# A change to a kernel

A Trainium2 kernel in raw Bass. Each change is traced through the code before it is run; then its result is given, and at the end why.

## The inputs

From the reference program:

~~~python
kernel_name = 'mk_vit_tower_d2_tok_img1024_r4_640e9c'
~~~

The reference program's inputs, by name, type and shape:

~~~text
x: float32 [64, 3, 128, 128]
L0_tok_W1: float32 [768, 256]
L0_tok_b1: float32 [256]
L0_tok_W2: float32 [256, 256]
L0_tok_b2: float32 [256]
L0_attn_Wq: float32 [256, 1024]
L0_attn_Wk: float32 [256, 1024]
L0_attn_Wv: float32 [256, 1024]
L0_attn_Wo: float32 [1024, 256]
L0_ffn_sh_gate: float32 [256, 128]
L0_ffn_sh_up: float32 [256, 128]
L0_ffn_sh_down: float32 [128, 256]
L0_ffn_r_gate: float32 [7, 256, 128]
L0_ffn_r_up: float32 [7, 256, 128]
L0_ffn_r_down: float32 [7, 128, 256]
L0_ffn_w_r: float32 [256, 7]
L0_ffn_b_r: float32 [7]
L0_ffn_routing_bias: float32 [7]
L1_attn_wq: float32 [256, 64]
L1_attn_bq: float32 [64]
L1_attn_wqc: float32 [64, 128]
L1_attn_bqc: float32 [128]
L1_attn_wqr: float32 [256, 128]
L1_attn_bqr: float32 [128]
L1_attn_wkv: float32 [256, 64]
L1_attn_bkv: float32 [64]
L1_attn_wkr: float32 [256, 128]
L1_attn_bkr: float32 [128]
L1_attn_wkc: float32 [64, 128]
L1_attn_bkc: float32 [128]
L1_attn_wv: float32 [64, 256]
L1_attn_bv: float32 [256]
L1_attn_wo: float32 [256, 256]
L1_attn_bo: float32 [256]
L1_ffn_router_weight: float32 [16, 256]
L1_ffn_router_bias: float32 [16]
L1_ffn_w_gate: float32 [16, 128, 256]
L1_ffn_w_up: float32 [16, 128, 256]
L1_ffn_w_down: float32 [16, 256, 128]
~~~

## The kernel

This version passes the check below. Parts that the changes do not touch are left out, as marked.

~~~python
import math
from dataclasses import dataclass
from contextlib import ExitStack
import numpy as np
import concourse.bass as bass
from concourse import mybir
F32 = mybir.dt.float32
F32R = mybir.dt.float32r
BF16 = mybir.dt.bfloat16
ALU = mybir.AluOpType
ACT = mybir.ActivationFunctionType
AX = mybir.AxisListType
P = 128
# ... lines 14 to 16 left out
SEQ = 64
# ... lines 18 to 20 left out
BLOCKS = TOKENS // P
CH = TILE // P
# ... lines 23 to 32 left out
HB0 = QKV0 // P
INNER = 128
WCOLS = 2 * D + D
# ... lines 36 to 41 stand in the diff
CHUNKS0 = ((0, 8), (8, 24), (24, 32))
MOVES0 = (("weights", 0), ("scatter", 0), ("scatter", 1), ("scatter", 2), ("gather", 0), ("gather", 1))
OWN_FROM0 = 1
PAUSE0 = 3
CHUNKS = ((0, 8), (8, 20), (24, 32))
# ... lines 47 to 50 left out
GROUPS, GROUP_K, TOP_K = 4, 2, 4
# ... lines 52 to 67 left out
def row_statistics(dve, core, st, stats, step, block, count):
    for c in range(count):
        last = dve.bn_stats(st[:, c, :], core.h[:, bass.ds(block + c, 1), :].rearrange("p a n -> p (a n)"))
# ... lines 71 to 73 left out
        last = dve.bn_aggr(st[:, c, 0:2], st[:, c, :])
    last.then_inc(stats, 1)
    dve.wait_ge(stats, 3 * step + 2)
    dve.tensor_scalar(core.mv[:, bass.ds(block, count), :], st[:, :, 0:2], 1.0, None, ALU.mult).then_inc(stats, 1)
# ... lines 78 to 83 left out
    _, values = nc.values_load_multi_w_load_instructions(two, engines=(mybir.EngineType.PE,), min_val=0, max_val=most)
    return values
class Core:
# ... lines 87 to 89 left out
        sb = self.sb
        self.h = sb(ctx, "h", [P, BLOCKS, D])
        self.mv = sb(ctx, "mv", [P, BLOCKS, 2])
        self.var_eps, self.rstd = sb(ctx, "var_eps", [P, BLOCKS]), sb(ctx, "rstd", [P, BLOCKS])
# ... lines 94 to 104 left out
        self.norm = Norm(self)
    def sb(self, ctx, name, shape, dt=F32):
        return ctx.enter_context(self.nc.sbuf_tensor(name, shape, dt))
    def ps(self, ctx, name, shape):
        return ctx.enter_context(self.nc.psum_tensor(name, shape, F32))
    def sem(self, name):
        if self.early is None:
            return self.ctx.enter_context(self.nc.semaphore(name))
        self.spent.append(self.early.enter_context(self.nc.semaphore(name)))
        return self.spent[-1]
# ... lines 115 to 118 left out
def patch_phase(core, stages, w_qk):
    nc, d = core.nc, core.dram
    with ExitStack() as ctx:
        sb = lambda name, shape, dt=F32: core.sb(ctx, "pa_" + name, shape, dt)
        sem = lambda name: core.sem("pa_" + name)
# ... lines 124 to 126 left out
        b1, b2, earlier = sb("b1", [P, KD]), sb("b2", [P, D]), sb("earlier", [P, P])
# ... lines 128 to 141 left out
        norm = core.norm
# ... lines 143 to 164 left out
        def _(act_e):
# ... lines 166 to 182 left out
            def pair(t2, last=False):
                for u in range(2):
# ... lines 185 to 189 left out
                    for m in range(KD):
                        done = act_e.activation(act[:, m, :], p_hid[u][:, m, :], ACT.Silu, bias=b1[:, m:m + 1])
                    done.then_inc(silu, 1)
# ... lines 193 to 198 left out
        def _(dve):
            for k in range(KP):
                dve.wait_ge(first_hi, k + 1)
                dve.tensor_tensor(w1[1][:, k, :], w1_in[:, k, :], w1[0][:, k, :].bitcast(F32), ALU.subtract)
                dve.tensor_tensor(xs[0][1][:, k, :], x[0][:, k, :], xs[0][0][:, k, :].bitcast(F32), ALU.subtract).then_inc(first_lo, 1)
            dve.wait_ge(w_hi, 1)
            dve.tensor_tensor(w2[1][:], w2_in[:], w2[0][:].bitcast(F32), ALU.subtract).then_inc(w_split, 1)
            def x_low(u, t):
                dve.wait_ge(x_hi, t)
                dve.tensor_tensor(xs[u][1][:], x[u][:], xs[u][0][:].bitcast(F32), ALU.subtract).then_inc(x_lo, 1)
# ... lines 209 to 217 left out
            def pair(t2, last=False):
                for u in range(2):
# ... lines 220 to 223 left out
                    dve.tensor_tensor(acts[1][:], act[:], acts[0][:].bitcast(F32), ALU.subtract).then_inc(act_lo, 1)
# ... lines 225 to 272 left out
class Norm:
    SPLIT = BLOCKS - 2 * CH
    EARLY, LATE = (0, SPLIT), (SPLIT, BLOCKS)
    def __init__(self, core):
        self.core = core
        self.eps_done, self.root_done, self.inverted, self.last_stats = (
            core.sem(f"norm_{n}") for n in ("eps", "root", "rstd", "last_stats"))
# ... lines 280 to 283 left out
    def root(self, act, blocks):
        part = self.core.var_eps[:, blocks[0]:blocks[1]]
        self.roots += 1
        act.wait_ge(self.eps_done, self.roots)
        act.activation(part, part, ACT.Sqrt).then_inc(self.root_done, 1)
    def invert(self, dve, blocks):
# ... lines 290 to 292 left out
        dve.reciprocal(self.core.rstd[:, cols], self.core.var_eps[:, cols]).then_inc(self.inverted, 1)
# ... lines 294 to 297 left out
    def last_tiles(self, dve, st, count=2):
# ... lines 299 to 306 left out
        last = dve.tensor_scalar(xn[:, c, 0:D], core.h[:, block, :].rearrange("p a n -> p (a n)"),
                                 core.mv[:, block, 0:1].rearrange("p a n -> p (a n)"), core.rstd[:, block],
                                 ALU.subtract, ALU.mult)
# ... lines 310 to 317 left out
        self.eng, self.sem, self.n = eng, sem, 0
# ... lines 319 to 331 left out
class Pairs:
    def __init__(self, chunks, rooms):
        own = lambda c: [("own", c, j) for j in range((chunks[c][1] - chunks[c][0]) // 2)]
        self.order = own(0) + own(1)
# ... lines 336 to 341 left out
        self.is_own = [kind == "own" for kind, _, _ in self.order]
        self.owns = [sum(self.is_own[:i]) for i in range(len(self.order))]
# ... lines 344 to 348 left out
        self.last_own = [max(i for i, pair in enumerate(self.order) if pair[:2] == ("own", c)) for c in range(len(chunks))]
# ... lines 350 to 353 left out
        at = step - stage
        i = at if at < self.first_move else at - PAUSE0
        return [i] if 0 <= i < len(self.order) and self.at(i) == at else []
def shared_phase(core, experts, width, top_k, chunks, moves, combine_step, next_w, row_of, weight):
# ... lines 358 to 360 left out
    counts = [high - low for low, high in chunks]
    rooms = [most_blocks(count * P, top_k, real) for count in counts]
    count, room = max(counts), max(rooms)
    plan = Pairs(chunks, rooms)
# ... lines 365 to 367 left out
    with ExitStack() as ctx:
        sb = lambda n, shape, dt=F32: core.sb(ctx, name + n, shape, dt)
        sem = lambda n: core.sem(name + n)
# ... lines 371 to 379 left out
        comb_, scores_, vals_, above_, equal_, rank_, sel_, restart_ = (
            sb(n, [P, count, width]) for n in ("comb", "scores", "vals", "above", "equal", "rank", "sel", "restart"))
        restart_e_ = {n: sb(f"restart_e{n}", [P, width, n]) for n in sorted(set(counts))}
        inc_, slot_ = sb("inc", [P, width * count]), rank_[:].rearrange("p b e -> p (b e)")
        sel_bf_ = sb("sel_bf", [P, width * count], BF16)
        top_, tally_ = sb("top", [P, count, 8]), sb("tally", [P, count])
# ... lines 386 to 393 left out
        p_lg = p_small[:, 0:2 * width]
        p_rank_, p_tot_ = (p_small[:, at:at + width * count] for at in (2 * width, 2 * width + width * count))
        norm = core.norm
        consts, w_first, w_here = sem("consts"), sem("w_first"), sem("w_here")
        xn_done, turned, xt_hi, xt_lo, projected = (sem(n) for n in ("xn_done", "turned", "xt_hi_done", "xt_lo_done", "projected"))
        logits, biased, sig, route, sel_ready, ranked, routed, known = (
            sem(n) for n in ("logits", "biased", "sig", "route", "sel_ready", "ranked", "routed", "known"))
# ... lines 401 to 408 left out
        burst, pace, chosen_in = (10, 99, 1), (1, 1, 2), 5
        def own_rows(n):
            return core.xn0[:, n, 0:D] if n < CH else xn[:, n - CH, :]
# ... lines 412 to 440 left out
        def _(pool):
# ... lines 442 to 460 left out
            def gather(c):
# ... lines 462 to 464 left out
                for i in range(STORES):
                    pool.wait_ge(y_stored[i], 16 * sum(x % STORES == i for x in range(plan.moves_in[c])))
                for g, (of, first) in enumerate(groups):
# ... lines 468 to 471 left out
                    for n in range(2):
                        for k in range(top_k):
                            pool.indirect_dma_start(out=yg[g % RING][:, n * top_k + k, :], out_offset=None,
                                                    in_=d["results0"][c][0:rooms[c] * P],
                                                    in_offset=bass.IndirectOffsetOnAxis(ap=row_of[:, first + n, k:k + 1], axis=0),
                                                    bounds_check=rooms[c] * P - 1, oob_is_err=False).then_inc(gathered[g % RING], 16)
# ... lines 478 to 485 left out
        def _(act):
# ... lines 487 to 510 left out
            for s in range(total):
# ... lines 512 to 522 left out
                for c in range(len(chunks)):
                    if s == plan.own_end[c] + 1:
                        act.wait_ge(biased, c + 1)
                        act.activation(scores_[:, 0:counts[c]], comb_[:, 0:counts[c]], ACT.Sigmoid).then_inc(sig, 1)
            norm.root(act, norm.EARLY)
        @block.vector
        def _(dve):
            then = Chain(dve, route)
            flat = lambda a: a.rearrange("p b e -> p (b e)")
            def normalise_pair(i):
                n = own_block(i)
                for m in (n, n + 1):
                    last = dve.tensor_scalar(own_rows(m), core.h[:, m, :], core.mv[:, m, 0:1], core.rstd[:, m:m + 1],
                                             ALU.subtract, ALU.mult)
                last.then_inc(xn_done, 1)
            def turned_low(i):
                dve.wait_ge(xt_hi, i + 1)
                dve.tensor_tensor(xt[1][i % 2][:], p_xt[i % 2][:], xt[0][i % 2][:].bitcast(F32), ALU.subtract).then_inc(xt_lo, 1)
            def take_logits(i):
                at = 2 * plan.order[i][2]
                dve.wait_ge(projected, i + 1)
                dve.tensor_tensor(comb_[:, at:at + 2, :], p_lg.rearrange("p (b e) -> p b e", e=width),
                                  bias[0][:].rearrange("p (b e) -> p b e", b=1).broadcast_to([P, 2, width]), ALU.add).then_inc(logits, 1)
            def hidden_values(i):
# ... lines 547 to 549 left out
                dve.tensor_tensor(gated[h % 2][:], gated[h % 2][:], up, ALU.mult).then_inc(valued, 1)
            def hidden_low(i):
                h = i
                dve.wait_ge(hid_hi, h + 1)
                dve.tensor_tensor(hid[1][h % 2][:], p_ht[:, 0:2 * P], hid[0][h % 2][:].bitcast(F32), ALU.subtract).then_inc(hid_lo, 1)
# ... lines 555 to 563 left out
            def routing(c):
                comb, scores, vals, above, equal, rank, sel, restart = rows_of(c)
                count, restart_e, placed = counts[c], restart_e_[counts[c]][:], equal
                low, high = chunks[c]
                wide, choices = [P, count, width], [P, count, top_k, width]
                top, tally = top_[:, 0:count], tally_[:, 0:count]
                inc, slot, p_rank, p_tot = (of_expert(part, c) for part in (inc_, slot_, p_rank_, p_tot_))
# ... lines 571 to 575 left out
                dve.wait_ge(logits, plan.owns[plan.last_own[c]] + 1)
                dve.tensor_tensor(comb, comb, bias[1][:].rearrange("p (c n) -> p c n", c=1).broadcast_to(wide), ALU.add).then_inc(biased, 1)
                yield
                dve.wait_ge(sig, c + 1)
# ... lines 580 to 594 left out
                dve.tensor_copy(of_expert(sel_bf_, c), sel.rearrange("p b e -> p e b")).then_inc(sel_ready, 1)
# ... lines 596 to 613 left out
                dve.tensor_scalar(row_of[:, low:high, :], top[:, :, 0:top_k], -1.0, None, ALU.add).then_inc(routed, 1)
# ... lines 615 to 661 left out
            pending = None
            for s in range(total):
# ... lines 664 to 688 left out
                for c in range(len(chunks)):
                    if s == plan.own_end[c] + 1:
                        pending = routing(c)
# ... lines 692 to 701 left out
        def _(pe):
# ... lines 703 to 708 left out
            def turn_pair(i):
                if plan.is_own[i]:
                    if plan.owns[i] >= CH // 2:
                        pe.wait_ge(xn_done, plan.owns[i] - CH // 2 + 1)
# ... lines 713 to 723 left out
            def project(i):
                pe.wait_ge(xt_lo, i + 1)
                of_block = lambda k, b: [part[i % 2][:, (2 * k + b) * P:(2 * k + b + 1) * P] for part in xt]
                if plan.is_own[i]:
                    o = plan.owns[i]
                    if o >= 1:
                        pe.wait_ge(logits, o)
                    if plan.order[i][1] > 0:
                        pe.wait_ge(routed, plan.order[i][1])
# ... lines 733 to 757 left out
            def down_product(i):
                h = i
                pe.wait_ge(hid_lo, h + 1)
                if i >= 2:
                    j = i - 2
                    if plan.is_own[j]:
                        pe.wait_ge(y_added, plan.owns[j] + 1)
# ... lines 765 to 771 left out
            def count_rows(c):
                chosen = slice(0, width * counts[c])
                pe.wait_ge(sel_ready, c + 1)
                pe.matmul(p_rank_[:, chosen], core.before_bf[:], sel_bf_[:, chosen], start=True, stop=True)
                pe.matmul(p_tot_[:, chosen], core.ones_bf[:], sel_bf_[:, chosen], start=True, stop=True).then_inc(ranked, 1)
# ... lines 777 to 791 left out
    stores = [(y_stored[i], 16 * sum(x % STORES == i for x in range(len(plan.of_move)))) for i in range(STORES)]
    return Late(d["results0"][-1][0:rooms[-1] * P], rooms[-1] * P, chunks[-1], top_k, row_of, weight, stores)
class Flow:
    def __init__(self, chunks, rooms, dense):
        self.dense_own = len(chunks)
        self.dense = list(range(*dense, 2))
# ... lines 798 to 803 stand in the diff
                self.order += [("sorted", c, j)]
                if late and j >= OWN_FROM:
                    self.order += late[j - OWN_FROM:j - OWN_FROM + 1]
        self.order += [("dense", d, 0) for d in range(1, len(self.dense))]
        self.is_own = [kind == "own" for kind, _, _ in self.order]
        self.is_sorted = [kind == "sorted" for kind, _, _ in self.order]
        before = lambda flags: [sum(flags[:i]) for i in range(len(flags))]
        self.owns, self.moves = before(self.is_own), before(self.is_sorted)
        self.results = before([not own for own in self.is_own])
        self.of_move = [i for i, moved in enumerate(self.is_sorted) if moved]
        self.of_dense = [i for i, item in enumerate(self.order) if item[0] == "dense"]
        self.moves_in = [sum(self.order[i][1] <= c for i in self.of_move) for c in range(len(chunks))]
        self.last_own = [max(i for i, item in enumerate(self.order) if item[:2] == ("own", c)) for c in range(len(spans))]
        self.units = [(i, j) for i, item in enumerate(self.order) for j in range(E1 if item[0] == "dense" else 1)]
        self.first_unit = [self.units.index((i, 0)) for i in range(len(self.order))]
        self.last_unit = [self.first_unit[i] + (E1 - 1 if item[0] == "dense" else 0) for i, item in enumerate(self.order)]
        self.hiddens = before([not self.is_own[i] for i, _ in self.units])
        self.turn_at = [-1 if i < 2 else self.first_unit[i - 1] + 1 if self.order[i - 1][0] == "dense" else self.last_unit[i - 2]
# ... lines 822 to 827 stand in the diff
        return self.units[step] if 0 <= step < len(self.units) else None
    def hidden(self, step):
        unit = self.unit(step)
        return unit if unit is not None and not self.is_own[unit[0]] else None
# ... lines 832 to 834 left out
def sorted_phase(core, experts, chunks, dense, moves, combine_step, out):
    nc, d = core.nc, core.dram
    name = "e1_"
    top_k, at_member = TOP_K, experts // GROUPS
    counts = [high - low for low, high in chunks]
    rooms = [most_blocks(n * P, top_k, experts) for n in counts]
# ... lines 841 to 847 stand in the diff
        sem = lambda n: core.sem(name + n)
        w = [sb("w_hi", [P, experts * WCOLS], F32R), sb("w_lo", [P, experts * WCOLS], F32R)]
# ... lines 850 to 853 left out
        gated = [sb(f"gated{i}", [P, 2, INNER]) for i in range(2)]
        hid = [[sb(f"hid_{part}{i}", [P, 2 * P], F32R) for i in range(2)] for part in ("hi", "lo")]
# ... lines 856 to 863 stand in the diff
        restart_l = [sb(f"restart_l{c}", [P, experts, n]) for c, n in enumerate(counts)]
        pick_ = [sb(f"pick{i}", [P, count, GROUPS]) for i in range(4)]
        wins, kept_ = sb("wins", [P, BLOCKS, GROUPS]), sb("kept", [P, count, GROUPS])
        sel_bf_ = sb("sel_bf", [P, experts * count], BF16)
        top_, tally_ = sb("top", [P, count, 8]), sb("tally", [P, count])
        nblk, cum, base, ones = (sb(n, [P, experts]) for n in ("nblk", "cum", "base", "ones"))
# ... lines 870 to 872 left out
        list_f = sb("list_f", [1, room])
        list_at = [sb(f"list_at{c}", [1, rooms[c]], mybir.dt.int32) for c in range(len(chunks))]
        st = sb("st", [P, CH, DVE_BN])
        p_xt, p_gu, p_y = ([core.ps(ctx, name + f"p_{n}{i}", [P, TILE]) for i in range(2)] for n in ("xt", "gu", "y"))
# ... lines 877 to 885 stand in the diff
        silu, valued, hid_turned, hid_hi, hid_lo, down, y_out = (
            sem(n) for n in ("silu", "valued", "hid_turned", "hid_hi_done", "hid_lo_done", "down", "y_out"))
# ... lines 888 to 892 left out
        def own_rows(n):
            return core.xn0[:, n, :] if n < CH else xn[:, n - CH, :]
        def first_block(i):
            kind, c, j = flow.order[i]
            if kind == "dense":
                return flow.dense[c]
            return (dense if c == flow.dense_own else chunks[c])[0] + 2 * j
# ... lines 900 to 904 left out
        def _(sp):
# ... lines 906 to 909 left out
            def load(x):
                _, c, j = flow.order[flow.of_move[x]]
                if j == 0:
                    sp.wait_ge(scattered[c], 16 * counts[c] * top_k)
# ... lines 914 to 931 left out
            sent, done = 0, 0
# ... lines 933 to 948 left out
            sp.wait_ge(stored, 16 * (len(entries) + len(flow.dense)))
        @block.gpsimd
        def _(pool):
# ... lines 952 to 957 left out
            pool.wait_ge(consts, GROUPS)
            pool.memset(restart[:, :, 0:1], 0.0)
# ... lines 960 to 965 stand in the diff
                    for k in range(top_k):
                        pool.indirect_dma_start(out=d["rows"][c][0:rooms[c] * P],
                                                out_offset=bass.IndirectOffsetOnAxis(ap=row_of[:, n, k:k + 1], axis=0),
                                                in_=own_rows(n), in_offset=None, bounds_check=rooms[c] * P - 1,
                                                oob_is_err=False).then_inc(scattered[c], 16)
            def gather(c):
                if c == 0:
                    for sent in range(sum(low < CH + top_k * RING for low, _ in chunks)):
                        pool.wait_ge(scattered[sent], 16 * counts[sent] * top_k)
                for i in range(STORES):
                    pool.wait_ge(y_stored[i], 16 * sum(x % STORES == i for x in range(flow.moves_in[c])))
                for g, (of, n) in enumerate(entries):
# ... lines 978 to 981 left out
                    for k in range(top_k):
                        pool.indirect_dma_start(out=yg[g % RING][:, k, :], out_offset=None,
                                                in_=d["results"][c][0:rooms[c] * P],
                                                in_offset=bass.IndirectOffsetOnAxis(ap=row_of[:, n, k:k + 1], axis=0),
                                                bounds_check=rooms[c] * P - 1, oob_is_err=False).then_inc(gathered[g % RING], 16)
# ... lines 987 to 992 left out
        def _(act):
            def turned_high(i):
                act.wait_ge(turned, i + 1)
                if i >= 2:
                    act.wait_ge(projected, flow.last_unit[i - 2] + 1)
# ... lines 998 to 1011 left out
            def result(u):
                h, i = flow.hiddens[u], flow.units[u][0]
                kind, at, _ = flow.order[i]
# ... lines 1015 to 1027 left out
            for s in range(total):
                if flow.hidden(s):
                    gate(s)
                for i in flow.turns(s):
                    turned_high(i)
                if flow.hidden(s - 1):
                    hidden_high(s - 1)
                if flow.hidden(s - 2) and flow.is_last(flow.units[s - 2]):
                    result(s - 2)
# ... lines 1037 to 1046 stand in the diff
            flat = lambda a: a.rearrange("p b e -> p (b e)")
            def normalise_pair(i):
                n = first_block(i)
                for m in (n, n + 1):
                    last = dve.tensor_scalar(own_rows(m), core.h[:, m, :], core.mv[:, m, 0:1], core.rstd[:, m:m + 1],
                                             ALU.subtract, ALU.mult)
                last.then_inc(xn_done, 1)
            def turned_low(i):
                dve.wait_ge(xt_hi, i + 1)
# ... lines 1056 to 1064 stand in the diff
                h = flow.hiddens[u]
                kind, at, _ = flow.order[i]
                dve.wait_ge(silu, h + 1)
                up = p_gu[h % 2][:].rearrange("p (b n) -> p b n", n=2 * INNER)[:, :, INNER:2 * INNER]
                if kind == "sorted":
                    dve.tensor_tensor(gated[h % 2][:], gated[h % 2][:], up, ALU.mult).then_inc(valued, 1)
# ... lines 1071 to 1075 left out
            def hidden_low(u):
                h = flow.hiddens[u]
                dve.wait_ge(hid_hi, h + 1)
                dve.tensor_tensor(hid[1][h % 2][:], p_ht[:, 0:2 * P], hid[0][h % 2][:].bitcast(F32), ALU.subtract).then_inc(hid_lo, 1)
            def chosen(low, high, comb, scores, signal):
                count = high - low
                wide = [P, count, experts]
                vals, above, equal, rank, sel = (part[:, 0:count] for part in (vals_, above_, equal_, rank_, sel_))
                pick, kept = [part[:, 0:count] for part in pick_], kept_[:, 0:count]
                top, tally = top_[:, 0:count], tally_[:, 0:count]
# ... lines 1086 to 1133 left out
                if signal is not None:
                    dve.tensor_copy(of_list(sel_bf_, count), sel.rearrange("p b e -> p e b")).then_inc(signal, 1)
                then(dve.tensor_tensor(comb, sel, scores, ALU.mult))
                yield
                then(dve.tensor_reduce(tally, comb, AX.X, ALU.add))
                then(dve.tensor_scalar(tally, tally, 1e-20, None, ALU.add))
                then(dve.reciprocal(tally, tally))
                then(dve.tensor_tensor(comb, comb, of_block(tally), ALU.mult))
                yield
            def of_list(part, count):
# ... lines 1144 to 1174 stand in the diff
                then(last)
                dve.tensor_scalar(row_of[:, low:high, :], top[:, :, 0:top_k], -1.0, None, ALU.add).then_inc(routed, 1)
                yield
                far = work[0:1, 0:rooms[c] * experts].rearrange("p (j e) -> p j e", e=experts)
                upto = cum[0:1].rearrange("p (j e) -> p j e", j=1).broadcast_to([1, rooms[c], experts])
                here = core.steps[0:1, 0:rooms[c]].rearrange("p (j e) -> p j e", e=1).broadcast_to([1, rooms[c], experts])
# ... lines 1181 to 1204 left out
            def add_dense(i):
                n = first_block(i)
                dve.wait_ge(y_out, flow.results[i] + 1)
                dve.tensor_tensor(core.h[:, n:n + 2, :], core.h[:, n:n + 2, :], y_dense[:], ALU.add).then_inc(dense_added, 1)
            dve.tensor_scalar(starts[:], core.steps[:, 0:count], float(P), None, ALU.mult)
# ... lines 1210 to 1252 stand in the diff
                for g in range(len(entries)):
                    if combine_at[g] == s:
                        combine(g)
# ... lines 1256 to 1259 left out
        def _(pe):
            columns = {}
            def find_lists(i):
# ... lines 1263 to 1265 left out
                columns[i] = both_values(nc, list_at[c][0:1, 2 * j:2 * j + 2], (experts - 1) * WCOLS)
            def turn_pair(i):
                kind = flow.order[i][0]
                if kind == "sorted":
                    x = flow.moves[i]
# ... lines 1271 to 1278 stand in the diff
                for k in range(KD):
                    for b in range(2):
                        last = pe.transpose(p_xt[i % 2][:, (2 * k + b) * P:(2 * k + b + 1) * P], rows[b][:, k * P:(k + 1) * P], core.ident[:])
# ... lines 1282 to 1284 left out
            def weights(i, j, b, at, n):
                if flow.order[i][0] == "dense":
                    at = j * WCOLS + at
                    return [part[:, at:at + n] for part in w]
# ... lines 1289 to 1300 stand in the diff
                                        start=k == 0, stop=k == KD - 1)
                last.then_inc(projected, 1)
            def project(u):
                i, j = flow.units[u]
# ... lines 1305 to 1307 left out
                if h == 0:
                    pe.wait_ge(w_here, 16 * 2 * (experts // 4))
# ... lines 1310 to 1332 left out
                                    weights(i, j, b, AT_DOWN, D), start=j == 0 and b == 0, stop=flow.is_last((i, j)) and b == 1, skip=True)
                last.then_inc(down, 1)
# ... lines 1335 to 1340 stand in the diff
                turn_pair(i)
            for s in range(total):
                if flow.hidden(s):
                    project(s)
                elif flow.unit(s):
                    router_logits(flow.units[s][0])
                for i in flow.turns(s):
                    turn_pair(i)
                if flow.unit(s + 1) and flow.is_sorted[flow.units[s + 1][0]]:
                    find_lists(flow.units[s + 1][0])
                if flow.hidden(s - 1):
                    turn_hidden(s - 1)
# ... lines 1353 to 1359 stand in the diff
        self.full, self.free, self.order, self.base, self.absent = full, free, order, base, absent
    def before(self, t, place):
        bank = self.order[place]
        same = lambda places: sum(self.order[n] == bank for n in places)
# ... lines 1364 to 1379 left out
def split_pieces(pool, w_in, w, src, pieces, here, done):
    for n in range(pieces):
        if n >= 2:
            pool.wait_ge(done, 2 * n - 2)
# ... lines 1384 to 1387 left out
def split_piece(pool, w_in, w, n, here, done):
    cols = slice(n * PIECE, (n + 1) * PIECE)
    pool.wait_ge(here[n % 2], 16 * (n // 2) + 16)
    pool.tensor_copy(w[0][:, cols], w_in[n % 2][:]).then_inc(done, 1)
    pool.wait_ge(done, 2 * n + 1)
    pool.tensor_tensor(w[1][:, cols], w_in[n % 2][:], w[0][:, cols].bitcast(F32), ALU.subtract).then_inc(done, 1)
def attention0_phase(core, w_in, w_qk):
    nc, d = core.nc, core.dram
    nb = HB0
    with ExitStack() as ctx:
        sb = lambda n, shape, dt=F32: core.sb(ctx, "a0_" + n, shape, dt)
        sem = lambda n: core.sem("a0_" + n)
# ... lines 1400 to 1412 left out
        norm = core.norm
# ... lines 1414 to 1417 left out
        xn_done, turned, xt_hi, xt_lo, residual = (sem(n) for n in ("xn_done", "turned", "xt_hi_done", "xt_lo_done", "residual"))
# ... lines 1419 to 1452 left out
        def _(pool):
# ... lines 1454 to 1458 left out
            def split_expert(e):
# ... lines 1460 to 1464 left out
                pool.tensor_tensor(e_lo[:], e_in, e_hi.bitcast(F32), ALU.subtract).then_inc(e_split, 1)
# ... lines 1466 to 1483 left out
        def _(act):
# ... lines 1485 to 1492 left out
            def exp(g, c):
                act.wait_ge(s_out, g + 1)
                act.activation(s[c][:], s[c][:], ACT.Exp, scale=1.0 / math.sqrt(DK0)).then_inc(exp_done, 1)
# ... lines 1496 to 1527 left out
        def _(dve):
            def shift(g, c):
                scores = p_s[:].rearrange("p a (r k) -> p (a r) k", k=SEQ)
                masks = core.mask[:].rearrange("p (r k) -> p r k", r=1).broadcast_to([P, 2 * PAIRS, SEQ])
                dve.wait_ge(s_mm, g + 1)
                dve.tensor_tensor(row_groups(s[c]), scores, masks, ALU.add).then_inc(masked, 1)
# ... lines 1534 to 1536 left out
                dve.tensor_tensor(row_groups(s[c]), row_groups(s[c]), per_row(mx), ALU.subtract).then_inc(s_out, 1)
            def softmax(g, c):
# ... lines 1539 to 1544 left out
                dve.tensor_tensor(row_groups(s[c]), row_groups(s[c]), per_row(total), ALU.mult).then_inc(p_done, 1)
# ... lines 1546 to 1559 left out
            def body(t, last=False):
                dve.wait_ge(xt_hi, t + 1)
                dve.tensor_tensor(flat3(xt[1]), flat3(p_o), flat3(xt[0]).bitcast(F32), ALU.subtract).then_inc(xt_lo, 1)
# ... lines 1563 to 1573 left out
                if not last:
                    hold(dve, residual, t + 1)
                    normalise(dve, core, xn, t + 1).then_inc(xn_done, 1)
# ... lines 1577 to 1613 left out
        def _(pe):
# ... lines 1615 to 1632 left out
            def scores(t, g, c):
# ... lines 1634 to 1718 left out
def attention1_phase(core, w, late):
    nc, d = core.nc, core.dram
    with ExitStack() as ctx:
        sb = lambda n, shape, dt=F32: core.sb(ctx, "a1_" + n, shape, dt)
        sem = lambda n: core.sem("a1_" + n)
# ... lines 1724 to 1744 left out
        norm = core.norm
        c_in, zeros, kc_ready = sem("c_in"), sem("zeros"), sem("kc_bias_done")
        late_in, late_half, late_added = sem("late_in"), sem("late_half"), sem("late_added")
        xn_done, turned, xt_hi, xt_lo, residual = (sem(n) for n in ("xn_done", "turned", "xt_hi_done", "xt_lo_done", "residual"))
# ... lines 1749 to 1763 left out
        def _(pool):
            for part in vz:
                done = pool.memset(part[:], 0.0)
# ... lines 1767 to 1786 left out
            def pair(t2, last=False):
                for u in range(2):
# ... lines 1789 to 1791 left out
                    few = late.chunk[0] + CH * u if is_first(t2) else None
# ... lines 1793 to 1818 left out
        def _(act):
# ... lines 1820 to 1831 left out
            def queries_keys(n, u):
# ... lines 1833 to 1835 left out
                for head in range(2):
                    done = act.activation(kz[u][:, 1, :, head, :], by_image(rope[2][:]), ACT.Gelu, scale=head_mask[:, head:head + 1])
# ... lines 1838 to 1841 left out
                for head in range(2):
                    done = act.activation(kz[u][:, 0, :, head, :], by_image(p_j[:, 0, :]), ACT.Gelu,
                                          scale=head_mask[:, head:head + 1], bias=kc_bias[:, head:head + 1])
                done.then_inc(j.free[0], 1)
            def values_out(n, u):
                for i, place in enumerate(V):
                    bank = j.order[place]
                    j.wait_full(act, n, place)
                    for head in range(2):
                        rows, cols = slice(SEQ * head, SEQ * (head + 1)), slice(head * DK1, (head + 1) * DK1)
                        done = act.copy(vz[u][rows, 2 * i:2 * i + 2, :, cols],
# ... lines 1853 to 1860 left out
            def output_high(g):
                act.wait_ge(o_mm, g + 1)
                at_least(act, w_mm, g)
                for b in range(KD):
                    done = act.activation(ot[0][:, b], p_o[:, b * P:(b + 1) * P], ACT.Identity, bias=bias[:, 7 + b:8 + b])
# ... lines 1866 to 1907 left out
        def _(dve):
# ... lines 1909 to 1924 left out
            def shift(g, c):
                scores = p_s[:].rearrange("p a (r k) -> p (a r) k", k=SEQ)
# ... lines 1927 to 1935 left out
            def output_low(g):
                dve.wait_ge(ot_hi, g + 1)
                for b in range(KD):
                    done = dve.scalar_tensor_tensor(ot[1][:, b], p_o[:, b * P:(b + 1) * P], bias[:, 7 + b:8 + b],
# ... lines 1940 to 1993 left out
            def add_late():
                low, high = late.chunk
# ... lines 1996 to 2021 left out
        def _(pe):
# ... lines 2023 to 2052 left out
            def scores(n, u, g, c):
# ... lines 2054 to 2145 left out
def pack_attention0(wq, wk, wv, wo):
    qk = np.stack([rows_to_blocks(w).reshape(P, KD, HB0, P) for w in (wq, wk)], axis=1)
    parts = [qk.transpose(0, 3, 1, 2, 4).reshape(P, -1), rows_to_blocks(wv).reshape(P, -1), rows_to_blocks(wo).reshape(P, -1)]
    flat = np.concatenate(parts, axis=1)
# ... lines 2150 to 2159 left out
def pack_attention1(w):
# ... lines 2161 to 2166 left out
    flat = np.concatenate(parts, axis=1)
    flat = np.concatenate([flat, np.zeros((P, 4096 - flat.shape[1]), np.float32)], axis=1)
# ... lines 2169 to 2177 left out
    wait, apart = ((14, 1.9), (5, 1.9), (4, 2.2))[c]
    return wait + math.ceil(apart * (entry + 1))
def combine0(c, entry):
    wait, apart = ((8, 1.9), (5, 1.9))[c]
# ... lines 2182 to 2184 left out
        core = Core(nc, ctx, dram)
# ... lines 2186 to 2201 left out
def kernel(**inputs):
# ... lines 2203 to 2228 left out
    at = np.arange(SEQ)
# ... lines 2230 to 2234 left out
    rooms = [most_blocks((high - low) * P, 2, E0 - 1) * P for low, high in CHUNKS0]
    dram["rows0"] = [nc.dram_tensor(f"rows0_{c}", (rows, D), F32).ap() for c, rows in enumerate(rooms)]
    dram["results0"] = [nc.dram_tensor(f"results0_{c}", (rows, D), F32).ap() for c, rows in enumerate(rooms)]
    rooms = [most_blocks((high - low) * P, TOP_K, E1) * P for low, high in CHUNKS]
    dram["rows"] = [nc.dram_tensor(f"rows{c}", (rows, D), F32).ap() for c, rows in enumerate(rooms)]
# ... lines 2240 to 2244 left out
~~~

## The check

Each version is built for the chip and then run in the instruction-level simulator with its race detector on. The run must end, and the outputs must be finite and agree with the reference within bounds. A version can fail by a data race, a semaphore race, a deadlock, NaN or inf, wrong values, a read of memory that it has not written, or a refusal by the build. The simulator fills memory that was never written with NaN and refuses most reads of bytes that still belong to an earlier tile.

## Change 1, to the kernel above

~~~diff
--- before.py
+++ after.py
@@ -36,6 +36,7 @@
 AT_DOWN = 2 * D
 RING = 3
 OWN_FROM = 2
+FRONT_PIECES = 3
 def most_blocks(tokens, top_k, experts):
     full = (tokens * top_k - experts) // P + experts
     return full + full % 2
@@ -798,6 +799,7 @@
         spans = list(chunks) + [dense]
         own = lambda c: [("own", c, j) for j in range((spans[c][1] - spans[c][0]) // 2)]
         self.order = own(0) + own(self.dense_own) + own(1) + [("dense", 0, 0)]
+        self.front = len(self.order) - 1
         for c in range(len(chunks)):
             late = own(c + 2) if c + 2 < len(chunks) else []
             for j in range(rooms[c] // 2):
@@ -822,6 +824,28 @@
                         for i in range(len(self.order))]
         self.turn_at[self.of_move[0]] = self.first_unit[self.of_move[0]] - 1
         self.chunk_end = [self.last_unit[max(i for i in self.of_move if self.order[i][1] == c)] for c in range(len(chunks))]
+        self.plan, self.chosen_at = self.routing_plan([high - low for low, high in spans])
+    def routing_plan(self, counts):
+        dense_first = self.first_unit[self.of_dense[0]]
+        chosen_pieces = [10 + math.ceil(count / 6) for count in counts]
+        left = [[c, chosen_pieces[c] + (1 if c == self.dense_own else 8)] for c in (0, self.dense_own, *range(1, self.dense_own))]
+        done, chosen_at, plan = [0] * len(counts), {}, []
+        for s in range(len(self.units) + 5):
+            now, budget = [], FRONT_PIECES if s < dense_first else 1
+            while left:
+                c, pieces = left[0]
+                due = s == dense_first - 1 and self.dense_own in [of for of, _ in left]
+                due = due or s < dense_first and chosen_pieces[c] - 1 <= done[c] <= chosen_pieces[c]
+                if s < self.last_unit[self.last_own[c]] or budget <= 0 and not due:
+                    break
+                now.append(c)
+                done[c], budget = done[c] + 1, budget - 1
+                if done[c] == chosen_pieces[c] - 1:
+                    chosen_at[c] = s
+                if done[c] == pieces:
+                    left.pop(0)
+            plan.append(now)
+        return plan, chosen_at
     def turns(self, step):
         return [i for i, at in enumerate(self.turn_at) if at == step]
     def unit(self, step):
@@ -841,7 +865,7 @@
     flow = Flow(chunks, rooms, dense)
     total = len(flow.units) + 5
     entries = [(c, n) for c, chunk in enumerate(chunks) for n in range(*chunk)]
-    count, room, few = max(counts), max(rooms), dense[1] - dense[0]
+    count, room = max(counts), max(rooms)
     LOADS, STORES = 4, 2
     with ExitStack() as ctx:
         sb = lambda n, shape, dt=F32: core.sb(ctx, name + n, shape, dt)
@@ -856,8 +880,10 @@
         y = [sb(f"y{i}", [P, 2, D]) for i in range(STORES)]
         y_dense = sb("y_dense", [P, 2, D])
         yg = [xn[:, top_k * i:top_k * (i + 1), :] for i in range(RING)]
-        comb_, scores_, rank_, restart = (sb(n, [P, count, experts]) for n in ("comb", "scores", "rank", "restart"))
-        comb_dense, scores_dense = (sb(n, [P, few, experts]) for n in ("comb_dense", "scores_dense"))
+        rank_, restart = (sb(n, [P, count, experts]) for n in ("rank", "restart"))
+        combs, scores_of = ([sb(f"{n}{c}", [P, high - low, experts]) for c, (low, high) in enumerate(list(chunks) + [dense])]
+                            for n in ("comb", "scores"))
+        comb_dense = combs[flow.dense_own]
         work = sb("work", [P, max(4 * count * experts, experts * room)])
         vals_, above_, equal_, sel_ = (
             work[:, i * count * experts:(i + 1) * count * experts].rearrange("p (b e) -> p b e", e=experts) for i in range(4))
@@ -877,9 +903,9 @@
         p_ht, p_small = core.ps(ctx, name + "p_ht", [P, TILE]), core.ps(ctx, name + "p_small", [P, TILE])
         p_lg = p_small[:, 0:2 * experts]
         p_rank_, p_tot_ = (p_small[:, at:at + experts * count] for at in (2 * experts, 2 * experts + experts * count))
-        chosen_in = [10 + math.ceil(n / 6) for n in counts]
         norm = core.norm
         consts, w_here = sem("consts"), sem("w_here")
+        xn_early, counted = sem("xn_early"), sem("counted")
         xn_done, turned, xt_hi, xt_lo, projected = (sem(n) for n in ("xn_done", "turned", "xt_hi_done", "xt_lo_done", "projected"))
         logits, sig, route, sel_ready, ranked, routed, known = (
             sem(n) for n in ("logits", "sig", "route", "sel_ready", "ranked", "routed", "known"))
@@ -960,6 +986,12 @@
             for part in restart_l:
                 last = pool.memset(part[:, :, 0:1], 0.0)
             last.then_inc(consts, 1)
+            for i in range(CH // 2, flow.front):
+                n = first_block(i)
+                for m in (n, n + 1):
+                    last = pool.tensor_scalar(own_rows(m), core.h[:, m, :], core.mv[:, m, 0:1], core.rstd[:, m:m + 1],
+                                              ALU.subtract, ALU.mult)
+                last.then_inc(xn_early, 1)
             def scatter(c):
                 pool.wait_ge(routed, c + 1)
                 for n in range(*chunks[c]):
@@ -1037,10 +1069,9 @@
                 for c in sigmoids:
                     if s == flow.last_unit[flow.last_own[c]]:
                         act.wait_ge(logits, flow.owns[flow.last_own[c]] + 1)
-                        scores, comb = (scores_dense, comb_dense) if c == flow.dense_own else (scores_[:, 0:counts[c]], comb_[:, 0:counts[c]])
-                        act.activation(scores[:], comb[:], ACT.Sigmoid).then_inc(sig, 1)
-                        if c == 1:
-                            norm.root(act, norm.LATE)
+                        act.activation(scores_of[c][:], combs[c][:], ACT.Sigmoid).then_inc(sig, 1)
+                if s == flow.first_unit[flow.of_dense[0]] + 2:
+                    norm.root(act, norm.LATE)
         @block.vector
         def _(dve):
             then = Chain(dve, route)
@@ -1056,9 +1087,8 @@
                 dve.tensor_tensor(xt[1][i % 2][:], p_xt[i % 2][:], xt[0][i % 2][:].bitcast(F32), ALU.subtract).then_inc(xt_lo, 1)
             def take_logits(i):
                 _, c, j = flow.order[i]
-                comb = comb_dense if c == flow.dense_own else comb_
                 dve.wait_ge(projected, flow.first_unit[i] + 1)
-                dve.tensor_tensor(comb[:, 2 * j:2 * j + 2, :], p_lg.rearrange("p (b e) -> p b e", e=experts),
+                dve.tensor_tensor(combs[c][:, 2 * j:2 * j + 2, :], p_lg.rearrange("p (b e) -> p b e", e=experts),
                                   bias[0][:].rearrange("p (b e) -> p b e", b=1).broadcast_to([P, 2, experts]), ALU.add).then_inc(logits, 1)
             def hidden_values(u):
                 i, j = flow.units[u]
@@ -1144,31 +1174,34 @@
                 return part[:, 0:experts * count].rearrange("p (e b) -> p e b", b=count)
             def dense_weights():
                 dve.wait_ge(sig, sigmoids.index(flow.dense_own) + 1)
-                yield from chosen(*dense, comb_dense[:], scores_dense[:], None)
+                yield from chosen(*dense, comb_dense[:], scores_of[flow.dense_own][:], None)
                 then(dve.tensor_scalar(comb_dense[:], comb_dense[:], 2.5, None, ALU.mult))
             def routing(c):
                 low, high = chunks[c]
                 count = counts[c]
-                comb, scores, top, sel = comb_[:, 0:count], scores_[:, 0:count], top_[:, 0:count], sel_[:, 0:count]
+                comb, scores, top, sel = combs[c][:], scores_of[c][:], top_[:, 0:count], sel_[:, 0:count]
                 dve.wait_ge(sig, sigmoids.index(c) + 1)
                 yield from chosen(low, high, comb, scores, sel_ready)
                 inc, slot = of_list(flat(above_), count), of_list(flat(equal_), count)
                 placed = rank_[:, 0:count]
-                p_rank, p_tot = of_list(p_rank_, count), of_list(p_tot_, count)
+                rank, tot = of_list(flat(vals_), count), of_list(flat(rank_), count)
                 each_list = [P, experts, count]
                 dve.wait_ge(ranked, c + 1)
-                then(dve.tensor_tensor_scan(flat(inc), flat(restart_l[c][:]), flat(p_tot), 0.0, ALU.mult, ALU.add))
+                then(dve.tensor_copy(tot, of_list(p_tot_, count)))
+                dve.tensor_copy(rank, of_list(p_rank_, count)).then_inc(counted, 1)
+                then(dve.tensor_tensor_scan(flat(inc), flat(restart_l[c][:]), flat(tot), 0.0, ALU.mult, ALU.add))
                 each = starts[:, 0:count].rearrange("p (e b) -> p e b", e=1).broadcast_to(each_list)
                 then(dve.tensor_tensor(slot, inc[:, :, count - 1:count].broadcast_to(each_list), each, ALU.is_gt))
                 then(dve.tensor_reduce(nblk[:], slot, AX.X, ALU.add))
                 yield
-                then(dve.tensor_tensor(inc, inc, p_tot, ALU.subtract))
+                then(dve.tensor_tensor(inc, inc, tot, ALU.subtract))
                 then(dve.tensor_tensor_scan(cum[:], ones[:], nblk[:], 0.0, ALU.mult, ALU.add))
                 then(dve.tensor_tensor(base[:], cum[:], nblk[:], ALU.subtract))
                 bases = base[:].rearrange("p (e b) -> p e b", b=1).broadcast_to(each_list)
                 then(dve.scalar_tensor_tensor(inc, bases, float(P), inc, ALU.mult, ALU.add))
                 yield
-                then(dve.tensor_tensor(slot, inc, p_rank, ALU.add))
+                dve.wait_ge(counted, c + 1)
+                then(dve.tensor_tensor(slot, inc, rank, ALU.add))
                 then(dve.scalar_tensor_tensor(placed, slot.rearrange("p e b -> p b e"), 1.0, sel, ALU.add, ALU.mult))
                 for n in range(count):
                     last = dve.max(top[:, n, :], placed[:, n, :])
@@ -1210,43 +1243,24 @@
             dve.wait_ge(consts, GROUPS + 1)
             for i in flow.turns(-1):
                 turned_low(i)
-            for i in flow.turns(0):
-                normalise_pair(i)
-            pending, of = None, None
+            routings = [routing(c) for c in range(len(chunks))] + [dense_weights()]
             for s in range(total):
                 if flow.hidden(s):
                     hidden_values(s)
                 elif flow.unit(s):
-                    i = flow.units[s][0]
-                    if pending is not None and of != flow.dense_own:
-                        for _ in pending:
-                            pass
-                        pending = None
-                    take_logits(i)
+                    take_logits(flow.units[s][0])
                 for i in flow.turns(s + 1):
-                    if flow.is_own[i]:
+                    if flow.is_own[i] and i >= flow.front:
                         normalise_pair(i)
                 for i in flow.turns(s):
                     turned_low(i)
                 if flow.hidden(s - 1):
                     hidden_low(s - 1)
-                if pending is not None:
-                    for _ in range(3 if of == flow.dense_own else 1):
-                        next(pending, None)
-                if s == flow.last_unit[flow.last_own[0]]:
-                    for _ in routing(0):
-                        pass
-                if s == flow.last_unit[flow.last_own[flow.dense_own]]:
-                    pending, of = dense_weights(), flow.dense_own
-                if s == flow.last_unit[flow.last_own[1]]:
-                    for _ in pending:
-                        pass
+                for c in flow.plan[s]:
+                    next(routings[c], None)
+                if s == flow.first_unit[flow.of_dense[0]] + 1:
                     norm.last_tiles(dve, st, count=1)
-                for c in range(1, len(chunks)):
-                    if s == flow.last_unit[flow.last_own[c]]:
-                        pending, of = routing(c), c
-                        next(pending)
-                if s == flow.last_unit[flow.last_own[1]] + 3:
+                if s == flow.first_unit[flow.of_dense[0]] + 4:
                     norm.invert(dve, norm.LATE)
                 if s in add_at:
                     add_dense(add_at[s])
@@ -1271,8 +1285,10 @@
                     pe.wait_ge(loaded[x % LOADS], 16 * (x // LOADS + 1))
                     rows = [moved[x % LOADS][:, b, :] for b in range(2)]
                 else:
-                    if kind == "own" and flow.owns[i] >= CH // 2:
-                        pe.wait_ge(xn_done, flow.owns[i] - CH // 2 + 1)
+                    if kind == "own" and i >= flow.front:
+                        pe.wait_ge(xn_done, flow.owns[i] - flow.front + 1)
+                    elif kind == "own" and i >= CH // 2:
+                        pe.wait_ge(xn_early, i - CH // 2 + 1)
                     rows = [own_rows(first_block(i) + b) for b in range(2)]
                 if i >= 2:
                     pe.wait_ge(xt_lo, i - 1)
@@ -1289,12 +1305,13 @@
                 at = columns[i][b] + at
                 return [part[:, bass.ds(at, n)] for part in w]
             def router_logits(i):
-                o, c = flow.owns[i], flow.order[i][1]
+                o = flow.owns[i]
                 pe.wait_ge(xt_lo, i + 1)
                 if o >= 1:
                     pe.wait_ge(logits, o)
-                if c > 0:
-                    pe.wait_ge(routed, 1 if c == flow.dense_own else c)
+                past = sum(at < flow.first_unit[i] for c, at in flow.chosen_at.items() if c != flow.dense_own)
+                if past:
+                    pe.wait_ge(counted, past)
                 for b in range(2):
                     for k in range(KD):
                         last = product3(pe, p_lg[:, b * experts:(b + 1) * experts], of_block(i, k, b), [part[:, k, :] for part in wr],
@@ -1335,6 +1352,7 @@
             def count_rows(c):
                 of_chunk = slice(0, experts * counts[c])
                 pe.wait_ge(sel_ready, c + 1)
+                pe.wait_ge(logits, sum(own and at <= flow.chosen_at[c] for own, at in zip(flow.is_own, flow.first_unit)))
                 pe.matmul(p_rank_[:, of_chunk], core.before_bf[:], sel_bf_[:, of_chunk], start=True, stop=True)
                 pe.matmul(p_tot_[:, of_chunk], core.ones_bf[:], sel_bf_[:, of_chunk], start=True, stop=True).then_inc(ranked, 1)
             for i in flow.turns(-1):
@@ -1353,7 +1371,7 @@
                 if flow.hidden(s - 2):
                     down_product(s - 2)
                 for c in range(len(chunks)):
-                    if s == flow.last_unit[flow.last_own[c]] + (0 if c == 0 else chosen_in[c] - 1):
+                    if s == flow.chosen_at[c]:
                         count_rows(c)
 class Banks:
     def __init__(self, full, free, order, base=(0, 0), absent=()):
~~~

### Trace

1. The hunks, in order.
- `FRONT_PIECES = 3` is a new constant.
- `Flow.front` is the number of own pairs before the first dense item.
- `routing_plan` yields `plan` (generator pieces per step) and `chosen_at` (the step of each count matmul).
- `few` is dropped.
- `comb_`/`scores_` and the dense pair become per-span `combs[c]`, `scores_of[c]`.
- `chosen_in` goes; semaphores `xn_early`, `counted` arrive.
- Pool normalises pairs `CH // 2` to `front - 1` into `xn`.
- ACT: the sigmoid reads the new tiles, and the LATE root moves to dense first unit + 2.
- DVE: `take_logits` writes `combs[c]`. `routing` copies `p_tot_`, `p_rank_` from PSUM into the `rank_` and `vals_` storage. The main loop follows `flow.plan`; `last_tiles` and `invert` move.
- PE: `turn_pair` waits `xn_early` or a rebased `xn_done`; `router_logits` waits `counted` instead of `routed`; `count_rows` waits `logits` and runs at `chosen_at`.

2. Sizes. `CHUNKS` gives counts 8, 12, 8. The gap 20 to 24 fits the dense span, so `dense_own` is 3 with two pairs. Order: own(0) at 0..3, own(3) at 4..5, own(1) at 6..11, dense 0 at 12. So `front` is 12 and units 0..11 are single. CH = 4 is consistent with the two pairs in `xn0`. The definition of E1 is left out; 16 is used below, and later unit numbers depend on it.

3. Pool normalisation. i = 2 gives blocks 4,5; i = 3 gives 6,7; i = 4,5 give 20..23; i = 6..11 give 8..19. All are below SPLIT = 24, so `rstd` belongs to EARLY. Is `rstd` ready for another engine? The first printed DVE action used to be `normalise_pair` with no wait for `inverted`, and pairs 0 and 1 are turned from `xn0` without `xn_done`, so EARLY comes from the preceding phase. The end of that phase is left out; a block boundary separates the engines. LATE `invert` writes columns 24 to 31, disjoint from these reads. The operands are SBUF fp32 with two fp32 [P,1] scalars, and no PSUM is touched.

4. `xn_early` counts. Pool makes 10 increments. PE waits `i - CH // 2 + 1`: i = 2 waits 1, i = 6 waits 5, i = 11 waits 10. Only the second instruction of a pair increments. The Trainium skill's GPSIMD page says completion needs all eight cores, and each core takes its share in order, so the first instruction is done too. Late own pairs have `owns` = 12..15 and wait `xn_done` 1..4; DVE increments only for `i >= flow.front`, four times. Pairs 0 and 1 wait nothing, as before. Closed by the matching formulas.

5. Do scatter DMAs read `xn` before the Pool writes land? The same skill page warns that Pool instructions are no barrier. `scatter(0)` waits `routed`, which follows sigmoid, logits and the PE transposes that waited `xn_early`; chunk 1 is the same. Later `core.h` writers (`add_dense`, `combine`) follow `y_out` or gathers, hence those transposes. Gathers write `yg` over `xn` after `scattered` and `y_stored`. Ordered.

6. The plan by hand. `chosen_pieces` = 12, 12, 12, 11. `left` = (0,20), (3,12), (1,20), (2,20).
- s = 3: chunk 0 reaches 3; s = 4: 6; s = 5: 9.
- s = 6: 10, 11 (`chosen_at[0]` = 6), 12, and by `due` also 13.
- s = 7: 16; s = 8: 19; s = 9: 20 and popped, then dense 2.
- s = 10: dense 5; s = 11: `due` carries dense to 12; popped before unit 12.
- s = 12: chunk 1 reaches 1, then one per step: 11 at s = 22 (`chosen_at[1]`), 13 at 24, 20 at 31.
- Chunk 2: the last late own unit is 37, so 1 at 37, 11 at 47, 20 at 56.

7. Can the front deadlock? With Y yields in `chosen`, the printed tail puts `sel_ready` in piece Y-1 and the `ranked` wait in piece Y+1. The yields in the middle of `chosen` are left out. `chosen_pieces` and the +1 for dense (one scaling after the last yield) agree with Y = 12 for 8 blocks. Then at s = 6 DVE runs piece 11 (`sel_ready`), 12, and 13 (wait `ranked`, copies, `counted`). PE at s = 6 does `router_logits(6)`, `turn_pair(8)`, then `count_rows(0)`. It waits `sel_ready` 1 and `logits` 7; `take_logits(6)` precedes the pieces on DVE. `turned_low(8)` needs `turn_pair(8)`, which precedes `count_rows(0)`. No cycle. At s = 7 PE waits `counted` 1, already given. A Y one larger would leave piece 13 without the `ranked` wait and hang at s = 7, since `take_logits(7)` needs PE; the old constant and dense total point away from that.

8. Chunk 1. PE at s = 22 waits `sel_ready` 2 and `logits` 12. DVE reaches piece 11 at s = 22 after `hidden_values(22)` and `hidden_low(21)`; PE issued `project(22)` and `turn_hidden(21)` before `count_rows`. DVE waits `ranked` 2 at s = 24. The first late own is unit 31: `past` = 2, and `counted` 2 came at s = 24. Chunk 2: all 16 logits are taken by s = 37, and 47 follows. No cycle.

9. PSUM `p_small`. The skill's PSUM page makes any two cross-engine accesses to one bank and quadrant at the same time a collision. `count_rows` writes after every `p_lg` read so far (`logits` wait); `router_logits` writes after both count copies. `counted` rides the second copy, and `then` has completed the first. Chunk 1's count matmuls follow `sel_ready` 2, after chunk 0's reads. The later arithmetic reads SBUF copies only. Closed by `pe.wait_ge(counted, past)` and the `logits` wait.

10. Copies. `tot` sits in `rank_`, and `placed` overwrites it only after `inc - tot` has gone through `then`. `rank` sits in `vals_`, disjoint from `above_`, `equal_`, `sel_`, and its read follows `dve.wait_ge(counted, c + 1)`. The order 0, 1, 2 makes the count right. `sel_bf_` is rewritten only after the previous `ranked` wait.
Is `flat(rank_)` legal on a tensor rather than a slice? Elsewhere `[:]` comes first; the tensor interface describes `tensor.rearrange(...)`, so it should build, with a residual doubt.

11. Shared scratch. `work`, `top_`, `tally_`, `pick` serve one generator at a time, since `left` is served from its head. Chunk 0 ends before dense starts, dense before chunk 1. Meanwhile `take_logits` for own(1) and the sigmoids write `combs[1]` and `scores_of[1]`, now separate. The dense weights are complete at s = 11 before `hidden_values(12)`. SBUF grows by about 2 KiB per partition; the total cannot be formed.

12. LATE norm. `last_tiles` is at s = 13, ACT root at s = 14, `invert` at s = 16. DVE step 13 needs nothing from ACT beyond step 13, so the root wait is met; `invert` follows ACT step 14. The first late own pair (unit 31) turns at about s = 29, normalised one step earlier, after 16.

13. Deadlines. Chunk 0 routing finishes at s = 9, before unit 28. Chunk 1 finishes at 31, long before its sorted units; chunk 2 at 56, while chunk 1 units are still running. Routing arithmetic is unchanged.

14. Weighing. No certain fault appears. The riskiest new access is PE writing logits into `p_small` next to the DVE count reads, closed by `pe.wait_ge(counted, past)`. What remains is the unseen yield count (a hang if one larger) and `flat(rank_)` (a build error). The forecast is a pass.

Verdict before the run: it passes the check (chance of passing: 77 in 100).

### Result

The version passed the check. It also gave the right result on a Trainium2 chip.

## Why change 1 passed

A near version failed with a data race:

~~~text
PsumBankConflict: PSUM bank conflict (core 0): DVE READ(e1_p_small) and the earlier PE WRITE(e1_p_small) both use PSUM bank 7, partitions 0-31, and nothing orders them: the earlier instruction is PE instruction #8564 and engine DVE is only synchronized with PE instructions through #8552.
Prior Instruction I-21515 :  PE Matmult out=[dt.float32@e1_p_small_set+16:[[512, 128], [1, 16]]] in=[dt.float32r@wr_hi1_set+16:[[32, 128], [1, 16]], dt.float32r@e1_xt_lo0_set+384:[[512, 128], [1, 128]]] start_tensor_calc=False stop_tensor_calc=True tile_size=(128, 128) tile_position=(0, 0)  update:S[e1_projected]++1
[cut]
~~~

From that version to this one:

~~~diff
--- before.py
+++ after.py
@@ -836,4 +836,5 @@
                 c, pieces = left[0]
                 due = s == dense_first - 1 and self.dense_own in [of for of, _ in left]
+                due = due or s < dense_first and chosen_pieces[c] - 1 <= done[c] <= chosen_pieces[c]
                 if s < self.last_unit[self.last_own[c]] or budget <= 0 and not due:
                     break
@@ -905,5 +906,5 @@
         norm = core.norm
         consts, w_here = sem("consts"), sem("w_here")
-        xn_early = sem("xn_early")
+        xn_early, counted = sem("xn_early"), sem("counted")
         xn_done, turned, xt_hi, xt_lo, projected = (sem(n) for n in ("xn_done", "turned", "xt_hi_done", "xt_lo_done", "projected"))
         logits, sig, route, sel_ready, ranked, routed, known = (
@@ -1184,13 +1185,15 @@
                 inc, slot = of_list(flat(above_), count), of_list(flat(equal_), count)
                 placed = rank_[:, 0:count]
-                p_rank, p_tot = of_list(p_rank_, count), of_list(p_tot_, count)
+                rank, tot = of_list(flat(vals_), count), of_list(flat(rank_), count)
                 each_list = [P, experts, count]
                 dve.wait_ge(ranked, c + 1)
-                then(dve.tensor_tensor_scan(flat(inc), flat(restart_l[c][:]), flat(p_tot), 0.0, ALU.mult, ALU.add))
+                then(dve.tensor_copy(tot, of_list(p_tot_, count)))
+                dve.tensor_copy(rank, of_list(p_rank_, count)).then_inc(counted, 1)
+                then(dve.tensor_tensor_scan(flat(inc), flat(restart_l[c][:]), flat(tot), 0.0, ALU.mult, ALU.add))
                 each = starts[:, 0:count].rearrange("p (e b) -> p e b", e=1).broadcast_to(each_list)
                 then(dve.tensor_tensor(slot, inc[:, :, count - 1:count].broadcast_to(each_list), each, ALU.is_gt))
                 then(dve.tensor_reduce(nblk[:], slot, AX.X, ALU.add))
                 yield
-                then(dve.tensor_tensor(inc, inc, p_tot, ALU.subtract))
+                then(dve.tensor_tensor(inc, inc, tot, ALU.subtract))
                 then(dve.tensor_tensor_scan(cum[:], ones[:], nblk[:], 0.0, ALU.mult, ALU.add))
                 then(dve.tensor_tensor(base[:], cum[:], nblk[:], ALU.subtract))
@@ -1198,5 +1201,6 @@
                 then(dve.scalar_tensor_tensor(inc, bases, float(P), inc, ALU.mult, ALU.add))
                 yield
-                then(dve.tensor_tensor(slot, inc, p_rank, ALU.add))
+                dve.wait_ge(counted, c + 1)
+                then(dve.tensor_tensor(slot, inc, rank, ALU.add))
                 then(dve.scalar_tensor_tensor(placed, slot.rearrange("p e b -> p b e"), 1.0, sel, ALU.add, ALU.mult))
                 for n in range(count):
@@ -1306,4 +1310,7 @@
                 if o >= 1:
                     pe.wait_ge(logits, o)
+                past = sum(at < flow.first_unit[i] for c, at in flow.chosen_at.items() if c != flow.dense_own)
+                if past:
+                    pe.wait_ge(counted, past)
                 for b in range(2):
                     for k in range(KD):
@@ -1346,4 +1353,5 @@
                 of_chunk = slice(0, experts * counts[c])
                 pe.wait_ge(sel_ready, c + 1)
+                pe.wait_ge(logits, sum(own and at <= flow.chosen_at[c] for own, at in zip(flow.is_own, flow.first_unit)))
                 pe.matmul(p_rank_[:, of_chunk], core.before_bf[:], sel_bf_[:, of_chunk], start=True, stop=True)
                 pe.matmul(p_tot_[:, of_chunk], core.ones_bf[:], sel_bf_[:, of_chunk], start=True, stop=True).then_inc(ranked, 1)
~~~

PE writes logits to `p_lg` and counts to `p_rank_` and `p_tot_`, all parts of `p_small`. DVE reads the counts after `dve.wait_ge(ranked, c + 1)`, while PE may already be at the next `router_logits`.

The rule is in the message and in the Trainium skill's page "PSUM — Partial Sum Buffer": two engines must be ordered on a bank and quadrant, even for different columns.

The near version let DVE read `p_tot` and `p_rank` from PSUM over three pieces, and no wait in `router_logits` covered those reads. Its message names a DVE read of `e1_p_small` and a PE matmul at `+16` that updates `e1_projected`. That is the b = 1 half of a `router_logits`. The operand `e1_xt_lo0` means an even pair, likely pair 8 against chunk 0's count reads; the printed part of the message does not name the DVE instruction.

The passing version copies both counts at once, increments `counted`, and PE waits `pe.wait_ge(counted, past)`. The `due or ...` line runs piece 13 at step 6. Without it, that piece would come after `take_logits(7)` on DVE, while `router_logits(7)` waited for `counted` 1: a deadlock (not run). The `logits` wait in `count_rows` orders the opposite case, count matmuls after the DVE logit reads.

The trace in hindsight. The forecast was right. Step 9 decided it, with step 7 for the liveness of the new wait. The recount agrees: piece 13 at s = 6, `past` = 1 at unit 7, `logits` 7 and 12, late own pairs at units 31 to 37.

Step 3 is false in "The first printed DVE action used to be `normalise_pair`": the `starts` operation, the `consts` wait and `turned_low` are printed before it. Its claim that EARLY `rstd` is ready rested on left-out lines.

Step 7 rested on an unseen yield count and step 2 on a guessed 16 experts. The near message's `[1, 16]` output supports 16. The pass settles the yield doubt as far as a hang goes, and that `flat(rank_)` builds.

To carry over. When routing work is spread over steps in which PE keeps writing another part of the same PSUM bank, check that PE waits for the last DVE read of that bank. Then check that DVE reaches that read before any operation that needs the waiting PE instruction.
